# First full version of a FiLM-conditioned transformer block in raw Bass: weight-folding setup, attention stage and MLP stage, each in its own block

A Trainium2 kernel in raw Bass, reviewed for correctness before it was run.

## The reference

~~~python
import numpy as np
import jax
import jax.numpy as jnp
def _softmax(x, axis=-1):
    return jax.nn.softmax(x, axis=axis)
def _gelu(x):
    return jax.nn.gelu(x, approximate=True)
def _silu(x):
    return jax.nn.silu(x)
def _sigmoid(x):
    return jax.nn.sigmoid(x)
def _layernorm(x, axis=-1, eps=1e-05):
    m = jnp.mean(x, axis=axis, keepdims=True)
    v = jnp.var(x, axis=axis, keepdims=True)
    return (x - m) / jnp.sqrt(v + eps)
def _scatter_add(tgt, idx, src, axis=0):
    return tgt.at[idx].add(src)
def _segment_sum(src, seg, n):
    return jax.ops.segment_sum(src, seg, n)
kernel_name = 'mk_cond_seq_d1_seqx_r2_5cddd0'
def setup_inputs(seed: int=0):
    np.random.seed(seed)
    _w = jnp.asarray
    def _rec_inputs():
        import jax
        import jax.numpy as jnp
        _rk = jax.random.key(seed)
        x = 7.22e-05 + 1 * jax.random.normal(jax.random.fold_in(_rk, 1), (64, 128, 512), jnp.float32)
        _lenS = 128 - jax.random.randint(jax.random.fold_in(_rk, 7), (64,), 0, max(1, 128 // 4) + 1, jnp.int32)
        _lenS2 = 128 - jax.random.randint(jax.random.fold_in(_rk, 8), (64,), 0, max(1, 128 // 4) + 1, jnp.int32)
        cond_1024 = 0.0061147 + 1.02565 * jax.random.normal(jax.random.fold_in(_rk, 11), (64, 512), jnp.float32)
        return (x, cond_1024)
    x, cond_1024 = _rec_inputs()
    def _L0_cond_setup():
        import jax, jax.numpy as jnp
        import numpy as np
        DIM = 512
        MLP_RATIO = 4
        EPS = 1e-06
        def rmsnorm(x, w):
            return x * jax.lax.rsqrt(jnp.mean(x * x, axis=-1, keepdims=True) + EPS) * w
        def film(x, cond, w, b):
            ss = cond @ w + b
            scale, shift = jnp.split(ss, 2, axis=-1)
            return x * (1.0 + scale[:, None, :]) + shift[:, None, :]
        key = jax.random.key(seed)
        ks = jax.random.split(key, 16)
        B, N, D = (4, 1024, DIM)
        H = D * MLP_RATIO
        s = lambda fan_in: 1.0 / np.sqrt(fan_in)
        return {'x': jax.random.normal(ks[0], (B, N, D), jnp.float32), 'cond': jax.random.normal(ks[1], (B, D), jnp.float32), 'norm1_w': jnp.ones((D,), jnp.float32), 'film1_w': jax.random.normal(ks[2], (D, 2 * D), jnp.float32) * s(D), 'film1_b': jnp.zeros((2 * D,), jnp.float32), 'q_w': jax.random.normal(ks[3], (D, D), jnp.float32) * s(D), 'q_b': jnp.zeros((D,), jnp.float32), 'k_w': jax.random.normal(ks[4], (D, D), jnp.float32) * s(D), 'k_b': jnp.zeros((D,), jnp.float32), 'v_w': jax.random.normal(ks[5], (D, D), jnp.float32) * s(D), 'v_b': jnp.zeros((D,), jnp.float32), 'proj_w': jax.random.normal(ks[6], (D, D), jnp.float32) * s(D), 'proj_b': jnp.zeros((D,), jnp.float32), 'norm2_w': jnp.ones((D,), jnp.float32), 'film2_w': jax.random.normal(ks[7], (D, 2 * D), jnp.float32) * s(D), 'film2_b': jnp.zeros((2 * D,), jnp.float32), 'mlp_w1': jax.random.normal(ks[8], (D, H), jnp.float32) * s(D), 'mlp_b1': jnp.zeros((H,), jnp.float32), 'mlp_w2': jax.random.normal(ks[9], (H, D), jnp.float32) * s(H), 'mlp_b2': jnp.zeros((D,), jnp.float32)}
    _L0_cond_all = _L0_cond_setup()
    _L0_cond_in = {k: v for k, v in _L0_cond_all.items() if k in ('norm1_w', 'film1_w', 'film1_b', 'q_w', 'q_b', 'k_w', 'k_b', 'v_w', 'v_b', 'proj_w', 'proj_b', 'norm2_w', 'film2_w', 'film2_b', 'mlp_w1', 'mlp_b1', 'mlp_w2', 'mlp_b2')}
    del _L0_cond_all
    return {'x': x, 'cond_1024': cond_1024, 'L0_cond_norm1_w': _L0_cond_in['norm1_w'], 'L0_cond_film1_w': _L0_cond_in['film1_w'], 'L0_cond_film1_b': _L0_cond_in['film1_b'], 'L0_cond_q_w': _L0_cond_in['q_w'], 'L0_cond_q_b': _L0_cond_in['q_b'], 'L0_cond_k_w': _L0_cond_in['k_w'], 'L0_cond_k_b': _L0_cond_in['k_b'], 'L0_cond_v_w': _L0_cond_in['v_w'], 'L0_cond_v_b': _L0_cond_in['v_b'], 'L0_cond_proj_w': _L0_cond_in['proj_w'], 'L0_cond_proj_b': _L0_cond_in['proj_b'], 'L0_cond_norm2_w': _L0_cond_in['norm2_w'], 'L0_cond_film2_w': _L0_cond_in['film2_w'], 'L0_cond_film2_b': _L0_cond_in['film2_b'], 'L0_cond_mlp_w1': _L0_cond_in['mlp_w1'], 'L0_cond_mlp_b1': _L0_cond_in['mlp_b1'], 'L0_cond_mlp_w2': _L0_cond_in['mlp_w2'], 'L0_cond_mlp_b2': _L0_cond_in['mlp_b2']}
def reference(x, cond_1024, L0_cond_norm1_w, L0_cond_film1_w, L0_cond_film1_b, L0_cond_q_w, L0_cond_q_b, L0_cond_k_w, L0_cond_k_b, L0_cond_v_w, L0_cond_v_b, L0_cond_proj_w, L0_cond_proj_b, L0_cond_norm2_w, L0_cond_film2_w, L0_cond_film2_b, L0_cond_mlp_w1, L0_cond_mlp_b1, L0_cond_mlp_w2, L0_cond_mlp_b2):
    import jax
    import jax.numpy as jnp
    def _L0_cond_ref(x, cond, norm1_w, film1_w, film1_b, q_w, q_b, k_w, k_b, v_w, v_b, proj_w, proj_b, norm2_w, film2_w, film2_b, mlp_w1, mlp_b1, mlp_w2, mlp_b2):
        import jax, jax.numpy as jnp
        import numpy as np
        DIM = 512
        MLP_RATIO = 4
        EPS = 1e-06
        def rmsnorm(x, w):
            return x * jax.lax.rsqrt(jnp.mean(x * x, axis=-1, keepdims=True) + EPS) * w
        def film(x, cond, w, b):
            ss = cond @ w + b
            scale, shift = jnp.split(ss, 2, axis=-1)
            return x * (1.0 + scale[:, None, :]) + shift[:, None, :]
        B, N, D = x.shape
        x_in = x
        h = film(rmsnorm(x, norm1_w), cond, film1_w, film1_b)
        Q = h @ q_w + q_b
        K = h @ k_w + k_b
        V = h @ v_w + v_b
        scores = jnp.einsum('bnd,bmd->bnm', Q, K) * D ** (-0.5)
        attn = jax.nn.softmax(scores, axis=-1)
        out = jnp.einsum('bnm,bmd->bnd', attn, V)
        x = x_in + (out @ proj_w + proj_b)
        x_in = x
        h = film(rmsnorm(x, norm2_w), cond, film2_w, film2_b)
        h = jax.nn.gelu(h @ mlp_w1 + mlp_b1, approximate=False) @ mlp_w2 + mlp_b2
        return x_in + h
    x = _L0_cond_ref(x, cond_1024, L0_cond_norm1_w, L0_cond_film1_w, L0_cond_film1_b, L0_cond_q_w, L0_cond_q_b, L0_cond_k_w, L0_cond_k_b, L0_cond_v_w, L0_cond_v_b, L0_cond_proj_w, L0_cond_proj_b, L0_cond_norm2_w, L0_cond_film2_w, L0_cond_film2_b, L0_cond_mlp_w1, L0_cond_mlp_b1, L0_cond_mlp_w2, L0_cond_mlp_b2)
    return x
_drawn_inputs = setup_inputs
def setup_inputs(seed=0):
    import zlib
    import numpy as np
    out = dict(_drawn_inputs(seed))
    spreads = {'L0_cond_norm1_w': (1.0, 0.2),
     'L0_cond_film1_b': (0.0, 0.1),
     'L0_cond_q_b': (0.0, 0.1),
     'L0_cond_k_b': (0.0, 0.1),
     'L0_cond_v_b': (0.0, 0.1),
     'L0_cond_proj_b': (0.0, 0.1),
     'L0_cond_norm2_w': (1.0, 0.2),
     'L0_cond_film2_b': (0.0, 0.1),
     'L0_cond_mlp_b1': (0.0, 0.1),
     'L0_cond_mlp_b2': (0.0, 0.1)}
    factors = {}
    for name, (base, spread) in spreads.items():
        noise = np.random.default_rng([zlib.crc32(name.encode()), seed]).standard_normal(out[name].shape)
        drawn = base * np.exp(spread * noise) if base else spread * noise
        out[name] = jnp.asarray(drawn.astype(out[name].dtype))
    for name, factor in factors.items():
        out[name] = (out[name] * factor).astype(out[name].dtype)
    return out
~~~

## The kernel

A first version; none has passed the check yet.

The kernel folds `q_w`·`k_w`ᵀ and `v_w`·`proj_w` into two matrices once, then runs attention and the MLP over 16 groups of four batch rows. Large products use high and low float32r parts with three matmuls per product to stay close to fp32. Each engine runs its own loop over pairs of groups, and monotone semaphores let the normalisation of group n+1 overlap the matmuls of group n. Three blocks run in sequence, with `x2` in DRAM carrying the residual from attention to the MLP.

~~~python
from contextlib import ExitStack
import concourse.bass as bass
from concourse import mybir
F32 = mybir.dt.float32
F32R = mybir.dt.float32r
ACT = mybir.ActivationFunctionType
ALU = mybir.AluOpType
AX_X = mybir.AxisListType.X
P = 128
EPS = 1e-6
class Shapes:
    def __init__(self, x, w1):
        self.B, self.N, self.D = x.shape
        self.H = w1.shape[1]
        assert self.N == P and self.D % P == 0
        self.KD = self.D // P
        self.KH = self.H // P
        self.GB = 4
        self.TOK = self.GB * P
        self.GROUPS = self.B // self.GB
        self.PAIRS = self.GROUPS // 2
def column_map(s):
    at, out = 0, {}
    for name, n in (("n1", s.KD), ("f1b", 2 * s.KD), ("bq", s.KD), ("bk", s.KD), ("bv", s.KD),
                    ("n2", s.KD), ("f2b", 2 * s.KD), ("b1", s.KH)):
        out[name] = (at, at + n)
        at += n
    return out, at
def split3(hi_a, lo_a, hi_b, lo_b):
    return ((hi_a, hi_b), (hi_a, lo_b), (lo_a, hi_b))
def setup_stage(nc, s, dram, keep, cmap):
    KD, D = s.KD, s.D
    with ExitStack() as ctx:
        def sb(name, shape, dt=F32):
            return ctx.enter_context(nc.sbuf_tensor(name, shape, dt))
        def sem(name):
            return ctx.enter_context(nc.semaphore(name))
        wqT, wkT, wvT, wp = (sb(n, [P, KD, D]) for n in ("wqT", "wkT", "wvT", "wp"))
        f1w, f2w = (sb(n, [P, KD, 2 * D]) for n in ("f1w", "f2w"))
        condT = sb("condT", [P, KD, s.B])
        bv_wide = sb("bv_wide", [P, KD, P])
        bp_wide = sb("bp_wide", [P, D])
        scale_bias = sb("scale_bias", [P, 2, KD])
        prod = ctx.enter_context(nc.psum_tensor("prod", [P, 4, D], F32))
        vec = ctx.enter_context(nc.psum_tensor("vec", [P, D], F32))
        film = ctx.enter_context(nc.psum_tensor("film", [P, 2, 2 * KD, s.B], F32))
        loads = ("cols", "condT", "wqT", "wkT", "wvT", "wp", "f1w", "f2w", "bp", "b2")
        loaded = {n: sem("loaded_" + n) for n in loads}
        ident_zero, ident_done, ones_done = sem("ident_zero"), sem("ident_done"), sem("ones_done")
        bv_ready = sem("bv_ready")
        prod_full = [sem(f"prod_full{r}") for r in range(4)]
        prod_hi = [sem(f"prod_hi{r}") for r in range(4)]
        prod_lo = [sem(f"prod_lo{r}") for r in range(4)]
        vec_full, row_full, vec_read, row_read = sem("vec_full"), sem("row_full"), sem("vec_read"), sem("row_read")
        film_full = [sem("film_full0"), sem("film_full1")]
        one_plus, bias_products, coef_done = sem("one_plus"), sem("bias_products"), sem("coef_done")
        def col(name):
            a, b = cmap[name]
            return keep["cols"][:, a:b]
        block = ctx.enter_context(nc.Block())
        @block.sync
        def _(sp):
            def chunked(name):
                return dram[name].rearrange("(k p) n -> p k n", p=P)
            sp.dma_start(wqT[:], chunked("wqT")).then_inc(loaded["wqT"], 16)
            sp.dma_start(wkT[:], chunked("wkT")).then_inc(loaded["wkT"], 16)
            sp.dma_start(keep["cols"][:], dram["cols"]).then_inc(loaded["cols"], 16)
            sp.dma_start(wvT[:], chunked("wvT")).then_inc(loaded["wvT"], 16)
            sp.dma_start(wp[:], chunked("wp")).then_inc(loaded["wp"], 16)
            sp.dma_start(condT[:], chunked("condT")).then_inc(loaded["condT"], 16)
            sp.dma_start(f1w[:], chunked("f1w")).then_inc(loaded["f1w"], 16)
            sp.dma_start(bp_wide[:], dram["rows"][0:1, :].broadcast_to([P, D])).then_inc(loaded["bp"], 16)
            sp.dma_start(keep["b2_wide"][:], dram["rows"][1:2, :].broadcast_to([P, D])).then_inc(loaded["b2"], 16)
            sp.dma_start(f2w[:], chunked("f2w")).then_inc(loaded["f2w"], 16)
        @block.gpsimd
        def _(pool):
            nc.gpsimd.memset(keep["ident"][:], 0.0).then_inc(ident_zero, 1)
            pool.wait_ge(ident_zero, 1)
            nc.gpsimd.affine_select(out=keep["ident"][:], in_=keep["ident"][:], compare_op=ALU.not_equal, fill=1.0,
                                    base=0, pattern=[[-1, P]], channel_multiplier=1).then_inc(ident_done, 1)
            nc.gpsimd.memset(keep["ones"][:], 1.0).then_inc(ones_done, 1)
            nc.gpsimd.memset(keep["minus_half"][:], -0.5).then_inc(ones_done, 1)
        @block.tensor
        def _(pe):
            pe.wait_ge(loaded["wqT"], 16)
            pe.wait_ge(loaded["wkT"], 16)
            for m in range(KD):
                for k in range(KD):
                    mm = pe.matmul(prod[:, m, :], wqT[:, k, m * P:(m + 1) * P], wkT[:, k, :],
                                   start=k == 0, stop=k == KD - 1)
                mm.then_inc(prod_full[m], 1)
            pe.wait_ge(loaded["cols"], 16)
            for v, (w, b) in enumerate(((wkT, "bq"), (wqT, "bk"))):
                for m in range(KD):
                    for k in range(KD):
                        mm = pe.matmul(vec[:, v * KD + m:v * KD + m + 1], w[:, k, m * P:(m + 1) * P],
                                       col(b)[:, k:k + 1], start=k == 0, stop=k == KD - 1)
            mm.then_inc(vec_full, 1)
            pe.wait_ge(loaded["wvT"], 16)
            pe.wait_ge(loaded["wp"], 16)
            for m in range(KD):
                pe.wait_ge(prod_lo[m], 1)
                for k in range(KD):
                    mm = pe.matmul(prod[:, m, :], wvT[:, k, m * P:(m + 1) * P], wp[:, k, :],
                                   start=k == 0, stop=k == KD - 1)
                mm.then_inc(prod_full[m], 1)
            pe.wait_ge(bv_ready, 1)
            pe.wait_ge(vec_read, 2)
            for k in range(KD):
                mm = pe.matmul(vec[:], bv_wide[:, k, :], wp[:, k, :], start=k == 0, stop=k == KD - 1)
            mm.then_inc(row_full, 1)
            pe.wait_ge(loaded["condT"], 16)
            for f, (w, name) in enumerate(((f1w, "f1w"), (f2w, "f2w"))):
                pe.wait_ge(loaded[name], 16)
                for j in range(2 * KD):
                    for k in range(KD):
                        mm = pe.matmul(film[:, f, j, :], w[:, k, j * P:(j + 1) * P], condT[:, k, :],
                                       start=k == 0, stop=k == KD - 1)
                mm.then_inc(film_full[f], 1)
        @block.scalar
        def _(act):
            for w, hi in enumerate((keep["qk_hi"], keep["vp_hi"])):
                for m in range(KD):
                    act.wait_ge(prod_full[m], w + 1)
                    nc.scalar.copy(hi[:, m, :], prod[:, m, :]).then_inc(prod_hi[m], 1)
        @block.vector
        def _(dve):
            def low_parts(w, hi, lo):
                for m in range(KD):
                    dve.wait_ge(prod_hi[m], w + 1)
                    dve.tensor_tensor(lo[:, m, :], prod[:, m, :], hi[:, m, :].bitcast(F32),
                                      ALU.subtract).then_inc(prod_lo[m], 1)
            low_parts(0, keep["qk_hi"], keep["qk_lo"])
            dve.wait_ge(loaded["cols"], 16)
            for k in range(KD):
                last = dve.tensor_copy(bv_wide[:, k, :], col("bv")[:, k:k + 1].broadcast_to([P, P]))
            last.then_inc(bv_ready, 1)
            dve.wait_ge(vec_full, 1)
            dve.tensor_copy(keep["wk_bq"][:], vec[:, 0:KD]).then_inc(vec_read, 1)
            dve.tensor_copy(keep["wq_bk"][:], vec[:, KD:2 * KD]).then_inc(vec_read, 1)
            dve.tensor_tensor_reduce(keep["bq_bk_terms"][:], col("bq"), col("bk"), 1.0, 0.0, ALU.mult, ALU.add,
                                     keep["bq_bk"][:]).then_inc(bias_products, 1)
            for f, (b, n) in enumerate((("f1b", "n1"), ("f2b", "n2"))):
                dve.tensor_scalar(scale_bias[:, f, :], col(b)[:, 0:KD], 1.0, None, ALU.add).then_inc(one_plus, 1)
            low_parts(1, keep["vp_hi"], keep["vp_lo"])
            dve.wait_ge(row_full, 1)
            dve.wait_ge(loaded["bp"], 16)
            dve.tensor_tensor(keep["attn_bias"][:], vec[:], bp_wide[:], ALU.add).then_inc(row_read, 1)
            dve.wait_ge(one_plus, 2)
            for f, (b, n) in enumerate((("f1b", "n1"), ("f2b", "n2"))):
                dve.wait_ge(film_full[f], 1)
                for k in range(KD):
                    dve.tensor_scalar(keep["film"][f][:, k, :], film[:, f, k, :], scale_bias[:, f, k:k + 1],
                                      col(n)[:, k:k + 1], ALU.add, ALU.mult).then_inc(coef_done, 1)
                    dve.tensor_scalar(keep["film"][f][:, KD + k, :], film[:, f, KD + k, :],
                                      col(b)[:, KD + k:KD + k + 1], None, ALU.add).then_inc(coef_done, 1)
def attention_stage(nc, s, x_dram, x2_dram, keep):
    KD, GB, TOK, D = s.KD, s.GB, s.TOK, s.D
    SCALE = float(D) ** -0.5
    with ExitStack() as ctx:
        def sb(name, shape, dt=F32):
            return ctx.enter_context(nc.sbuf_tensor(name, shape, dt))
        def ps(name, shape):
            return ctx.enter_context(nc.psum_tensor(name, shape, F32))
        def sem(name):
            return ctx.enter_context(nc.semaphore("a_" + name))
        def sems(name, n):
            return [sem(f"{name}{i}") for i in range(n)]
        x_in = [sb(f"ax_in{p}", [P, GB, D]) for p in range(2)]
        x_norm = [sb(f"ax_norm{r}", [P, D]) for r in range(2)]
        square = sb("a_square", [P, D])
        sumsq, rstd = sb("a_sumsq", [P, GB]), sb("a_rstd", [P, GB])
        coef = sb("a_coef", [P, 2 * KD, GB])
        h = [sb(f"ah{p}", [P, KD, TOK]) for p in range(2)]
        h_hi = [sb(f"ah_hi{p}", [P, KD, TOK], F32R) for p in range(2)]
        h_lo = [sb(f"ah_lo{p}", [P, KD, TOK], F32R) for p in range(2)]
        key_bias = sb("a_key_bias", [P, TOK])
        g = sb("a_g", [P, KD, TOK])
        v_hi, v_lo = sb("av_hi", [P, GB, D], F32R), sb("av_lo", [P, GB, D], F32R)
        probs = sb("a_probs", [P, GB, P])
        top, bias, den, rden = (sb("a_" + n, [P, GB]) for n in ("top", "exp_bias", "den", "rden"))
        pT_hi, pT_lo = sb("apT_hi", [P, TOK], F32R), sb("apT_lo", [P, TOK], F32R)
        ring = [ps(f"a_ring{r}", [P, D]) for r in range(4)]
        turn = [ps(f"a_turn{r}", [P, KD, P]) for r in range(2)]
        score = ps("a_score", [P, GB, P])
        pT = ps("a_pT", [P, TOK])
        x_loaded, x2_stored = sems("x_loaded", 2), sems("x2_stored", 2)
        summed, mean_done, rstd_done = sem("summed"), sem("mean_done"), sem("rstd_done")
        normed, biased = sem("normed"), sem("biased")
        turn_full, turn_read = sems("turn_full", 2), sems("turn_read", 2)
        coef_ready, h_hi_done, h_lo_done, key_bias_done = (
            sem(n) for n in ("coef_ready", "h_hi_done", "h_lo_done", "key_bias_done"))
        ring_full, ring_read = sems("ring_full", 4), sems("ring_read", 4)
        v_hi_done, scored, top_done, bias_done, exp_done = (
            sem(n) for n in ("v_hi_done", "scored", "top_done", "bias_done", "exp_done"))
        pT_full, pT_hi_done, pT_read, rden_done = (
            sem(n) for n in ("pT_full", "pT_hi_done", "pT_read", "rden_done"))
        x_groups = x_dram.rearrange("(g b) t d -> g t b d", b=GB)
        x2_groups = x2_dram.rearrange("(g b) t d -> g t b d", b=GB)
        block = ctx.enter_context(nc.Block())
        def pairs(engine, body, first=None):
            if first:
                first()
            with engine.Fori(0, s.PAIRS - 1) as i:
                for p in range(2):
                    body(2 * i + p, p, i, True)
            i = s.PAIRS - 1
            for p in range(2):
                body(2 * i + p, p, i, p == 0)
        @block.sync
        def _(sp):
            def load(n, p):
                sp.dma_start(x_in[p][:], x_groups[n]).then_inc(x_loaded[p], 16)
            def group(n, p, i, _, more):
                for b in range(GB):
                    sp.wait_ge(ring_read[b], 3 * n + 3)
                sp.dma_start(x2_groups[n], x_in[p][:]).then_inc(x2_stored[p], 16)
                sp.wait_ge(x2_stored[p], 16 * i + 16)
                if more:
                    load(n + 2, p)
            load(0, 0)
            load(1, 1)
            with sp.Fori(0, s.PAIRS - 1) as i:
                for p in range(2):
                    group(2 * i + p, p, i, True, True)
            for p in range(2):
                group(2 * (s.PAIRS - 1) + p, p, s.PAIRS - 1, True, False)
        @block.gpsimd
        def _(pool):
            def norm(n, p):
                pool.wait_ge(summed, GB * n + GB)
                nc.gpsimd.tensor_scalar(rstd[:], sumsq[:], 1.0 / D, EPS, ALU.mult, ALU.add).then_inc(mean_done, 1)
                pool.wait_ge(mean_done, n + 1)
                nc.gpsimd.tensor_tensor(rstd[:], rstd[:], keep["minus_half"][:].broadcast_to([P, GB]),
                                        ALU.pow).then_inc(rstd_done, 1)
                pool.wait_ge(normed, GB * n + GB)
                for b in range(GB):
                    last = nc.gpsimd.tensor_tensor(x_in[p][:, b, :], x_in[p][:, b, :], keep["attn_bias"][:], ALU.add)
                last.then_inc(biased, 1)
            def group(n, p, i, more):
                if more:
                    norm(n + 1, 1 - p)
            pairs(pool, group, lambda: norm(0, 0))
        def transpose_x(pe, n, b):
            r = b % 2
            pe.wait_ge(normed, GB * n + b + 1)
            pe.wait_ge(turn_read[r], 2 * n + b // 2)
            for k in range(KD):
                mm = pe.transpose(turn[r][:, k, :], x_norm[r][:, k * P:(k + 1) * P], keep["ident"][:])
            mm.then_inc(turn_full[r], 1)
        @block.tensor
        def _(pe):
            def g_product(n, p):
                pe.wait_ge(h_hi_done, GB * n + GB)
                pe.wait_ge(h_lo_done, GB * n + GB)
                for j in range(KD):
                    pe.wait_ge(ring_read[j], 3 * n)
                    steps = [t for k in range(KD) for t in split3(
                        keep["qk_hi"][:, k, j * P:(j + 1) * P], keep["qk_lo"][:, k, j * P:(j + 1) * P],
                        h_hi[p][:, k, :], h_lo[p][:, k, :])]
                    for t, (a, m) in enumerate(steps):
                        mm = pe.matmul(ring[j][:], a, m, start=t == 0, stop=t == len(steps) - 1)
                    mm.then_inc(ring_full[j], 1)
            def v_product(n, p, b):
                pe.wait_ge(ring_read[b], 3 * n + 1)
                tok = slice(b * P, (b + 1) * P)
                steps = [t for k in range(KD) for t in split3(
                    h_hi[p][:, k, tok], h_lo[p][:, k, tok], keep["vp_hi"][:, k, :], keep["vp_lo"][:, k, :])]
                for t, (a, m) in enumerate(steps):
                    mm = pe.matmul(ring[b][:], a, m, start=t == 0, stop=t == len(steps) - 1)
                mm.then_inc(ring_full[b], 1)
            def scores(n, p):
                for j in range(KD):
                    pe.wait_ge(ring_read[j], 3 * n + 1)
                pe.wait_ge(key_bias_done, KD * n + KD)
                pe.wait_ge(exp_done, GB * n)
                for b in range(GB):
                    tok = slice(b * P, (b + 1) * P)
                    for k in range(KD):
                        pe.matmul(score[:, b, :], g[:, k, tok], h[p][:, k, tok], start=k == 0, stop=False)
                    mm = pe.matmul(score[:, b, :], key_bias[:, tok], keep["ones"][:], start=False, stop=True)
                mm.then_inc(scored, 1)
            def transpose_probs(n):
                pe.wait_ge(exp_done, GB * n + GB)
                pe.wait_ge(pT_read, n)
                for b in range(GB):
                    mm = pe.transpose(pT[:, b * P:(b + 1) * P], probs[:, b, :], keep["ident"][:])
                mm.then_inc(pT_full, 1)
            def output(n, b):
                pe.wait_ge(pT_read, n + 1)
                pe.wait_ge(ring_read[b], 3 * n + 2)
                tok = slice(b * P, (b + 1) * P)
                for t, (a, m) in enumerate(split3(pT_hi[:, tok], pT_lo[:, tok], v_hi[:, b, :], v_lo[:, b, :])):
                    mm = pe.matmul(ring[b][:], a, m, start=t == 0, stop=t == 2)
                mm.then_inc(ring_full[b], 1)
            def first():
                for b in range(GB):
                    transpose_x(pe, 0, b)
            def group(n, p, i, more):
                g_product(n, p)
                v_product(n, p, 0)
                scores(n, p)
                if more:
                    transpose_x(pe, n + 1, 0)
                    transpose_x(pe, n + 1, 1)
                v_product(n, p, 1)
                if more:
                    transpose_x(pe, n + 1, 2)
                    transpose_x(pe, n + 1, 3)
                v_product(n, p, 2)
                transpose_probs(n)
                v_product(n, p, 3)
                for b in range(GB):
                    output(n, b)
            pairs(pe, group, first)
        @block.scalar
        def _(act):
            def sum_squares(n, p, i_load, b):
                if b == 0:
                    act.wait_ge(x_loaded[p], 16 * i_load + 16)
                    act.wait_ge(rstd_done, n)
                nc.scalar.activation(square[:], x_in[p][:, b, :], ACT.Square,
                                     accum_out=sumsq[:, b:b + 1]).then_inc(summed, 1)
            def h_high(n, p, b):
                act.wait_ge(turn_read[b % 2], 2 * n + b // 2 + 1)
                nc.scalar.copy(h_hi[p][:, :, b * P:(b + 1) * P], h[p][:, :, b * P:(b + 1) * P]).then_inc(h_hi_done, 1)
            def v_high(n, b):
                act.wait_ge(ring_full[b], 3 * n + 2)
                nc.scalar.copy(v_hi[:, b, :], ring[b][:]).then_inc(v_hi_done, 1)
            def first():
                for b in range(GB):
                    sum_squares(0, 0, 0, b)
                for b in range(GB):
                    h_high(0, 0, b)
            def group(n, p, i, more):
                for j in range(KD):
                    act.wait_ge(ring_full[j], 3 * n + 1)
                    nc.scalar.activation(g[:, j, :], ring[j][:], ACT.Identity,
                                         bias=keep["wk_bq"][:, j:j + 1]).then_inc(ring_read[j], 1)
                    if more:
                        sum_squares(n + 1, 1 - p, i + p, j)
                v_high(n, 0)
                act.wait_ge(bias_done, n + 1)
                for b in range(GB):
                    nc.scalar.activation(probs[:, b, :], score[:, b, :], ACT.Exp, bias=bias[:, b:b + 1], scale=SCALE,
                                         accum_out=den[:, b:b + 1]).then_inc(exp_done, 1)
                if more:
                    h_high(n + 1, 1 - p, 0)
                    h_high(n + 1, 1 - p, 1)
                v_high(n, 1)
                if more:
                    h_high(n + 1, 1 - p, 2)
                    h_high(n + 1, 1 - p, 3)
                v_high(n, 2)
                act.wait_ge(pT_full, n + 1)
                nc.scalar.copy(pT_hi[:], pT[:]).then_inc(pT_hi_done, 1)
                v_high(n, 3)
            pairs(act, group, first)
        @block.vector
        def _(dve):
            def normalize(n, p, b):
                dve.wait_ge(rstd_done, n + 1)
                if b >= 2:
                    dve.wait_ge(turn_full[b % 2], 2 * n + b // 2)
                dve.tensor_scalar(x_norm[b % 2][:], x_in[p][:, b, :], rstd[:, b:b + 1], None,
                                  ALU.mult).then_inc(normed, 1)
            def take_coef(n):
                dve.tensor_copy(coef[:], keep["film"][0][:, :, bass.ds(GB * n, GB)]).then_inc(coef_ready, 1)
                dve.wait_ge(coef_ready, n + 1)
            def modulate(n, p, b):
                dve.wait_ge(turn_full[b % 2], 2 * n + b // 2 + 1)
                for k in range(KD):
                    last = dve.tensor_scalar(h[p][:, k, b * P:(b + 1) * P], turn[b % 2][:, k, :], coef[:, k, b:b + 1],
                                             coef[:, KD + k, b:b + 1], ALU.mult, ALU.add)
                last.then_inc(turn_read[b % 2], 1)
            def h_low(n, p, b):
                dve.wait_ge(h_hi_done, GB * n + b + 1)
                tok = slice(b * P, (b + 1) * P)
                dve.tensor_tensor(h_lo[p][:, :, tok], h[p][:, :, tok], h_hi[p][:, :, tok].bitcast(F32),
                                  ALU.subtract).then_inc(h_lo_done, 1)
            def key_terms(n, p):
                dve.wait_ge(turn_read[1], 2 * n + 2)
                dve.tensor_scalar(key_bias[:], h[p][:, 0, :], keep["wq_bk"][:, 0:1], keep["bq_bk"][:],
                                  ALU.mult, ALU.add).then_inc(key_bias_done, 1)
                for k in range(1, KD):
                    dve.wait_ge(key_bias_done, KD * n + k)
                    dve.scalar_tensor_tensor(key_bias[:], h[p][:, k, :], keep["wq_bk"][:, k:k + 1], key_bias[:],
                                             ALU.mult, ALU.add).then_inc(key_bias_done, 1)
            def v_low(n, b):
                dve.wait_ge(v_hi_done, GB * n + b + 1)
                dve.tensor_tensor(v_lo[:, b, :], ring[b][:], v_hi[:, b, :].bitcast(F32),
                                  ALU.subtract).then_inc(ring_read[b], 1)
            def first():
                normalize(0, 0, 0)
                normalize(0, 0, 1)
                take_coef(0)
                for b in range(GB):
                    modulate(0, 0, b)
                    if b + 2 < GB:
                        normalize(0, 0, b + 2)
                for b in range(GB):
                    h_low(0, 0, b)
                key_terms(0, 0)
            def group(n, p, i, more):
                q = 1 - p
                if more:
                    normalize(n + 1, q, 0)
                    normalize(n + 1, q, 1)
                v_low(n, 0)
                dve.wait_ge(scored, n + 1)
                dve.tensor_reduce(top[:], score[:], AX_X, ALU.max).then_inc(top_done, 1)
                dve.wait_ge(top_done, n + 1)
                dve.tensor_scalar(bias[:], top[:], -SCALE, None, ALU.mult).then_inc(bias_done, 1)
                if more:
                    take_coef(n + 1)
                    modulate(n + 1, q, 0)
                    normalize(n + 1, q, 2)
                    modulate(n + 1, q, 1)
                    normalize(n + 1, q, 3)
                    h_low(n + 1, q, 0)
                    h_low(n + 1, q, 1)
                v_low(n, 1)
                if more:
                    modulate(n + 1, q, 2)
                    modulate(n + 1, q, 3)
                    h_low(n + 1, q, 2)
                    h_low(n + 1, q, 3)
                v_low(n, 2)
                dve.wait_ge(exp_done, GB * n + GB)
                dve.reciprocal(rden[:], den[:]).then_inc(rden_done, 1)
                dve.wait_ge(pT_hi_done, n + 1)
                dve.tensor_tensor(pT_lo[:], pT[:], pT_hi[:].bitcast(F32), ALU.subtract).then_inc(pT_read, 1)
                v_low(n, 3)
                if more:
                    key_terms(n + 1, q)
                dve.wait_ge(rden_done, n + 1)
                dve.wait_ge(biased, n + 1)
                for b in range(GB):
                    dve.wait_ge(ring_full[b], 3 * n + 3)
                    dve.scalar_tensor_tensor(x_in[p][:, b, :], ring[b][:], rden[:, b:b + 1], x_in[p][:, b, :],
                                             ALU.mult, ALU.add).then_inc(ring_read[b], 1)
            pairs(dve, group, first)
def mlp_stage(nc, s, w1_dram, w2_dram, x2_dram, out_dram, keep):
    KD, KH, GB, TOK, D, H = s.KD, s.KH, s.GB, s.TOK, s.D, s.H
    with ExitStack() as ctx:
        def sb(name, shape, dt=F32):
            return ctx.enter_context(nc.sbuf_tensor(name, shape, dt))
        def ps(name, shape):
            return ctx.enter_context(nc.psum_tensor(name, shape, F32))
        def sem(name):
            return ctx.enter_context(nc.semaphore("m_" + name))
        def sems(name, n):
            return [sem(f"{name}{i}") for i in range(n)]
        w1_hi, w1_lo = sb("w1_hi", [P, KD, H], F32R), sb("w1_lo", [P, KD, H], F32R)
        w2_hi, w2_lo = sb("w2_hi", [P, KH, D], F32R), sb("w2_lo", [P, KH, D], F32R)
        x_in = [sb(f"mx_in{p}", [P, GB, D]) for p in range(2)]
        x_norm = [sb(f"mx_norm{r}", [P, D]) for r in range(2)]
        square = sb("m_square", [P, D])
        sumsq, rstd = sb("m_sumsq", [P, GB]), sb("m_rstd", [P, GB])
        coef = sb("m_coef", [P, 2 * KD, GB])
        h = [sb(f"mh{r}", [P, KD, P]) for r in range(2)]
        h_hi = [sb(f"mh_hi{p}", [P, KD, TOK], F32R) for p in range(2)]
        h_lo = [sb(f"mh_lo{p}", [P, KD, TOK], F32R) for p in range(2)]
        act_full = [sb(f"m_act{r}", [P, TOK]) for r in range(2)]
        act_hi = [sb(f"m_act_hi{r}", [P, TOK], F32R) for r in range(2)]
        act_lo = [sb(f"m_act_lo{r}", [P, TOK], F32R) for r in range(2)]
        hidden = [ps(f"m_hidden{r}", [P, TOK]) for r in range(2)]
        turn = [ps(f"m_turn{r}", [P, KD, P]) for r in range(2)]
        total = [ps(f"m_total{b}", [P, D]) for b in range(GB)]
        w_loaded, w_hi_done, w_lo_done = sems("w_loaded", 2), sem("w_hi_done"), sems("w_lo_done", 2)
        x_loaded, stored = sems("x_loaded", 2), sems("stored", 2)
        summed, mean_done, rstd_done = sem("summed"), sem("mean_done"), sem("rstd_done")
        normed, biased = sem("normed"), sem("biased")
        turn_full, turn_read = sems("turn_full", 2), sems("turn_read", 2)
        coef_ready, h_hi_done, h_lo_done = sem("coef_ready"), sem("h_hi_done"), sem("h_lo_done")
        hidden_full, hidden_read = sems("hidden_full", 2), sems("hidden_read", 2)
        act_hi_done, act_lo_done, act_used = sems("act_hi_done", 2), sems("act_lo_done", 2), sems("act_used", 2)
        total_full, total_read = sems("total_full", GB), sems("total_read", GB)
        TURN_AT = [5 + 2 * b for b in range(GB)]
        PIECE = GB * D
        pieces = [(w1_hi, w1_lo, w1_dram, k, H) for k in range(KD)]
        per = PIECE // D
        pieces += [(w2_hi, w2_lo, w2_dram, c, None) for c in range(KH // per)]
        def part(w, c, wide):
            if wide:
                return w[:, c, :]
            return w[:, c * per:(c + 1) * per, :].rearrange("p k n -> p (k n)")
        x2_groups = x2_dram.rearrange("(g b) t d -> g t b d", b=GB)
        out_groups = out_dram.rearrange("(g b) t d -> g t b d", b=GB)
        block = ctx.enter_context(nc.Block())
        def pairs(engine, body, first=None):
            if first:
                first()
            with engine.Fori(0, s.PAIRS - 1) as i:
                for p in range(2):
                    body(2 * i + p, p, i, True)
            i = s.PAIRS - 1
            for p in range(2):
                body(2 * i + p, p, i, p == 0)
        @block.sync
        def _(sp):
            for t, (_, _, w, c, wide) in enumerate(pieces):
                r = t % 2
                if t >= 2:
                    sp.wait_ge(w_lo_done[r], t // 2)
                src = w[c * P:(c + 1) * P, :] if wide else \
                    w[c * per * P:(c + 1) * per * P, :].rearrange("(k p) n -> p k n", p=P)
                dst = x_in[r][:].rearrange("p b d -> p (b d)") if wide else x_in[r][:]
                sp.dma_start(dst, src).then_inc(w_loaded[r], 16)
            def load(n, p):
                sp.dma_start(x_in[p][:], x2_groups[n]).then_inc(x_loaded[p], 16)
            def group(n, p, i, more):
                for b in range(GB):
                    sp.wait_ge(total_read[b], n + 1)
                sp.dma_start(out_groups[n], x_in[p][:]).then_inc(stored[p], 16)
                sp.wait_ge(stored[p], 16 * i + 16)
                if more:
                    load(n + 2, p)
            for p in range(2):
                sp.wait_ge(w_lo_done[p], len(pieces) // 2)
                load(p, p)
            with sp.Fori(0, s.PAIRS - 1) as i:
                for p in range(2):
                    group(2 * i + p, p, i, True)
            for p in range(2):
                group(2 * (s.PAIRS - 1) + p, p, s.PAIRS - 1, False)
        @block.gpsimd
        def _(pool):
            def norm(n, p):
                pool.wait_ge(summed, GB * n + GB)
                nc.gpsimd.tensor_scalar(rstd[:], sumsq[:], 1.0 / D, EPS, ALU.mult, ALU.add).then_inc(mean_done, 1)
                pool.wait_ge(mean_done, n + 1)
                nc.gpsimd.tensor_tensor(rstd[:], rstd[:], keep["minus_half"][:].broadcast_to([P, GB]),
                                        ALU.pow).then_inc(rstd_done, 1)
                pool.wait_ge(normed, GB * n + GB)
                for b in range(GB):
                    last = nc.gpsimd.tensor_tensor(x_in[p][:, b, :], x_in[p][:, b, :], keep["b2_wide"][:], ALU.add)
                last.then_inc(biased, 1)
            def group(n, p, i, more):
                if more:
                    norm(n + 1, 1 - p)
            pairs(pool, group, lambda: norm(0, 0))
        @block.tensor
        def _(pe):
            def transpose_x(n, b):
                r = b % 2
                pe.wait_ge(normed, GB * n + b + 1)
                pe.wait_ge(turn_read[r], 2 * n + b // 2)
                for k in range(KD):
                    mm = pe.transpose(turn[r][:, k, :], x_norm[r][:, k * P:(k + 1) * P], keep["ident"][:])
                mm.then_inc(turn_full[r], 1)
            def up(n, p, j):
                if j == 0:
                    pe.wait_ge(h_hi_done, GB * n + GB)
                    pe.wait_ge(h_lo_done, GB * n + GB)
                r = j % 2
                pe.wait_ge(hidden_read[r], KH // 2 * n + j // 2)
                steps = [t for k in range(KD) for t in split3(
                    w1_hi[:, k, j * P:(j + 1) * P], w1_lo[:, k, j * P:(j + 1) * P], h_hi[p][:, k, :], h_lo[p][:, k, :])]
                for t, (a, m) in enumerate(steps):
                    mm = pe.matmul(hidden[r][:], a, m, start=t == 0, stop=t == len(steps) - 1)
                mm.then_inc(hidden_full[r], 1)
            def down(n, j):
                r, use = j % 2, KH // 2 * n + j // 2
                pe.wait_ge(act_hi_done[r], use + 1)
                for b in range(GB):
                    tok = slice(b * P, (b + 1) * P)
                    if j == 0:
                        pe.wait_ge(total_read[b], n)
                    pe.matmul(total[b][:], act_hi[r][:, tok], w2_hi[:, j, :], start=j == 0, stop=False)
                    pe.matmul(total[b][:], act_hi[r][:, tok], w2_lo[:, j, :], start=False, stop=False)
                pe.wait_ge(act_lo_done[r], use + 1)
                for b in range(GB):
                    mm = pe.matmul(total[b][:], act_lo[r][:, b * P:(b + 1) * P], w2_hi[:, j, :],
                                   start=False, stop=j == KH - 1)
                    if j == KH - 1:
                        mm.then_inc(total_full[b], 1)
                if j < KH - 1:
                    mm.then_inc(act_used[r], 1)
            def first():
                for r in range(2):
                    pe.wait_ge(w_lo_done[r], len(pieces) // 2)
                for b in range(GB):
                    transpose_x(0, b)
            def group(n, p, i, more):
                up(n, p, 0)
                for j in range(KH):
                    if j + 1 < KH:
                        up(n, p, j + 1)
                    down(n, j)
                    if more and j in TURN_AT:
                        transpose_x(n + 1, TURN_AT.index(j))
            pairs(pe, group, first)
        @block.scalar
        def _(act):
            for t, (hi, _, _, c, wide) in enumerate(pieces):
                act.wait_ge(w_loaded[t % 2], 16 * (t // 2) + 16)
                nc.scalar.copy(part(hi, c, wide), x_in[t % 2][:].rearrange("p b d -> p (b d)")).then_inc(w_hi_done, 1)
            def sum_squares(n, p, i_load):
                act.wait_ge(x_loaded[p], 16 * i_load + 16)
                act.wait_ge(rstd_done, n)
                for b in range(GB):
                    nc.scalar.activation(square[:], x_in[p][:, b, :], ACT.Square,
                                         accum_out=sumsq[:, b:b + 1]).then_inc(summed, 1)
            def h_high(n, p, b):
                act.wait_ge(turn_read[b % 2], 2 * n + b // 2 + 1)
                nc.scalar.copy(h_hi[p][:, :, b * P:(b + 1) * P], h[b % 2][:]).then_inc(h_hi_done, 1)
            def gelu(n, j):
                r, use = j % 2, KH // 2 * n + j // 2
                act.wait_ge(hidden_full[r], use + 1)
                if r == 0:
                    act.wait_ge(act_used[0], use)
                elif j == 1:
                    act.wait_ge(total_full[GB - 1], n)
                else:
                    act.wait_ge(act_used[1], (KH // 2 - 1) * n + j // 2)
                b1 = keep["cols"][:, keep["b1_at"] + j:keep["b1_at"] + j + 1]
                nc.scalar.activation(act_hi[r][:], hidden[r][:], ACT.Gelu, bias=b1).then_inc(act_hi_done[r], 1)
                nc.scalar.activation(act_full[r][:], hidden[r][:], ACT.Gelu, bias=b1).then_inc(hidden_read[r], 1)
            def first():
                sum_squares(0, 0, 0)
                for b in range(GB):
                    h_high(0, 0, b)
            def group(n, p, i, more):
                for j in range(KH):
                    gelu(n, j)
                    if more and j == 3:
                        sum_squares(n + 1, 1 - p, i + p)
                    if more and j - 2 in TURN_AT:
                        h_high(n + 1, 1 - p, TURN_AT.index(j - 2))
            pairs(act, group, first)
        @block.vector
        def _(dve):
            for t, (hi, lo, _, c, wide) in enumerate(pieces):
                dve.wait_ge(w_hi_done, t + 1)
                dve.tensor_tensor(part(lo, c, wide), x_in[t % 2][:].rearrange("p b d -> p (b d)"),
                                  part(hi, c, wide).bitcast(F32), ALU.subtract).then_inc(w_lo_done[t % 2], 1)
            def normalize(n, p, b):
                dve.wait_ge(rstd_done, n + 1)
                if b >= 2:
                    dve.wait_ge(turn_full[b % 2], 2 * n + b // 2)
                dve.tensor_scalar(x_norm[b % 2][:], x_in[p][:, b, :], rstd[:, b:b + 1], None,
                                  ALU.mult).then_inc(normed, 1)
            def take_coef(n):
                dve.tensor_copy(coef[:], keep["film"][1][:, :, bass.ds(GB * n, GB)]).then_inc(coef_ready, 1)
                dve.wait_ge(coef_ready, n + 1)
            def modulate(n, b):
                dve.wait_ge(turn_full[b % 2], 2 * n + b // 2 + 1)
                for k in range(KD):
                    last = dve.tensor_scalar(h[b % 2][:, k, :], turn[b % 2][:, k, :], coef[:, k, b:b + 1],
                                             coef[:, KD + k, b:b + 1], ALU.mult, ALU.add)
                last.then_inc(turn_read[b % 2], 1)
            def h_low(n, p, b):
                dve.wait_ge(h_hi_done, GB * n + b + 1)
                tok = slice(b * P, (b + 1) * P)
                dve.tensor_tensor(h_lo[p][:, :, tok], h[b % 2][:], h_hi[p][:, :, tok].bitcast(F32),
                                  ALU.subtract).then_inc(h_lo_done, 1)
            def first():
                normalize(0, 0, 0)
                normalize(0, 0, 1)
                take_coef(0)
                for b in range(GB):
                    modulate(0, b)
                    if b + 2 < GB:
                        normalize(0, 0, b + 2)
                    h_low(0, 0, b)
            def group(n, p, i, more):
                for j in range(KH):
                    r, use = j % 2, KH // 2 * n + j // 2
                    dve.wait_ge(hidden_read[r], use + 1)
                    dve.tensor_tensor(act_lo[r][:], act_full[r][:], act_hi[r][:].bitcast(F32),
                                      ALU.subtract).then_inc(act_lo_done[r], 1)
                    if more and j == TURN_AT[0] - 1:
                        normalize(n + 1, 1 - p, 0)
                        normalize(n + 1, 1 - p, 1)
                        take_coef(n + 1)
                    if more and j - 1 in TURN_AT:
                        b = TURN_AT.index(j - 1)
                        modulate(n + 1, b)
                        if b + 2 < GB:
                            normalize(n + 1, 1 - p, b + 2)
                    if more and j - 2 in TURN_AT:
                        h_low(n + 1, 1 - p, TURN_AT.index(j - 2))
                dve.wait_ge(biased, n + 1)
                for b in range(GB):
                    dve.wait_ge(total_full[b], n + 1)
                    dve.tensor_tensor(x_in[p][:, b, :], total[b][:], x_in[p][:, b, :],
                                      ALU.add).then_inc(total_read[b], 1)
            pairs(dve, group, first)
def cond_block_kernel(nc, x, cols, rows, condT, wqT, wkT, wvT, wp, f1w, f2w, w1, w2, out, x2):
    s = Shapes(x, w1)
    cmap, _ = column_map(s)
    with ExitStack() as ctx:
        def sb(name, shape, dt=F32):
            return ctx.enter_context(nc.sbuf_tensor(name, shape, dt))
        keep = {
            "cols": sb("cols", [P, cols.shape[1]]),
            "ident": sb("ident", [P, P]),
            "minus_half": sb("minus_half", [P, 1]),
            "b2_wide": sb("b2_wide", [P, s.D]),
            "film": [sb(f"film_coef{f}", [P, 2 * s.KD, s.B]) for f in range(2)],
            "b1_at": cmap["b1"][0],
        }
        with ExitStack() as attn:
            def asb(name, shape, dt=F32):
                return attn.enter_context(nc.sbuf_tensor(name, shape, dt))
            keep |= {
                "ones": asb("ones", [P, P]),
                "attn_bias": asb("attn_bias", [P, s.D]),
                "wk_bq": asb("wk_bq", [P, s.KD]),
                "wq_bk": asb("wq_bk", [P, s.KD]),
                "bq_bk": asb("bq_bk", [P, 1]),
                "bq_bk_terms": asb("bq_bk_terms", [P, s.KD]),
            }
            keep |= {n: asb(n, [P, s.KD, s.D], F32R) for n in ("qk_hi", "qk_lo", "vp_hi", "vp_lo")}
            dram = {"cols": cols, "rows": rows, "condT": condT, "wqT": wqT, "wkT": wkT, "wvT": wvT, "wp": wp,
                    "f1w": f1w, "f2w": f2w}
            setup_stage(nc, s, dram, keep, cmap)
            attention_stage(nc, s, x, x2, keep)
        mlp_stage(nc, s, w1, w2, x2, out, keep)
def kernel(**inputs):
    import numpy as np
    import concourse.bacc as bacc
    from concourse.bass_utils import run_bass_kernel_spmd
    def get(name):
        return np.asarray(inputs["L0_cond_" + name])
    def columns(v):
        return v.reshape(-1, P).T
    packed = np.concatenate([columns(get(n)) for n in (
        "norm1_w", "film1_b", "q_b", "k_b", "v_b", "norm2_w", "film2_b", "mlp_b1")], axis=1)
    arrays = {
        "x": np.asarray(inputs["x"]),
        "cols": packed,
        "rows": np.stack([get("proj_b"), get("mlp_b2")]),
        "condT": np.asarray(inputs["cond_1024"]).T,
        "wqT": get("q_w").T, "wkT": get("k_w").T, "wvT": get("v_w").T, "wp": get("proj_w"),
        "f1w": get("film1_w"), "f2w": get("film2_w"), "w1": get("mlp_w1"), "w2": get("mlp_w2"),
    }
    arrays = {f"{k}_dram": np.ascontiguousarray(v) for k, v in arrays.items()}
    nc = bacc.Bacc("TRN2", target_bir_lowering=False, num_devices=1)
    args = [nc.dram_tensor(k, v.shape, mybir.dt.from_np(v.dtype), kind="ExternalInput").ap()
            for k, v in arrays.items()]
    shape = arrays["x_dram"].shape
    out = nc.dram_tensor("out_dram", shape, F32, kind="ExternalOutput").ap()
    x2 = nc.dram_tensor("x2_scratch", shape, F32, kind="Internal").ap()
    cond_block_kernel(nc, *args, out, x2)
    result = run_bass_kernel_spmd(nc, [arrays], core_ids=[0])
    return result.results[0]["out_dram"]
~~~

## The check

The check is the build for the chip, then a run in the instruction-level simulator with its race detector on. The run must end, and the outputs must be finite and agree with the reference within bounds. The ways it can end:

A. it passes
B. a data race: two accesses to the same memory (SBUF, PSUM or DRAM) that nothing orders, a PSUM bank conflict among them
C. a semaphore race: a wait that different increments can meet, or an increment or clear that is not ordered with a wait and can change what the wait sees
D. deadlock or hang: instructions wait on each other for ever, whether the build finds the cycle, the simulator stops, or the run times out
E. NaN or inf turns up in an output or on the way
F. wrong values: finite, but they differ from the reference by more than the check allows
G. a read of memory that was never written or still holds another tile's data, or an access out of bounds
H. the build refuses the kernel: no space, an operand or instruction that the hardware rules do not allow, or a check of the builder such as low-precision accumulation
I. the chip stops the program with an error

## The review, before the run

**Space.** The MLP stage is the largest. Its weights take 131072 B per partition, `x_in` 16384, `h_hi` and `h_lo` 32768, the activation tiles 12288, and the rest about 10.4 KB. The outer tiles add about 6.9 KB, so the total is near 209.8 KB. The Trainium skill's SBUF page leaves about 208 KiB (212992 B), so it fits with roughly 3 KB spare. PSUM uses 7, 8 and 8 banks in the three stages, and each accumulator is bank-aligned.

**Setup, PSUM.** `prod[m]` goes PE, ACT (`prod_hi`), DVE (`prod_lo`), then PE again behind `pe.wait_ge(prod_lo[m], 1)`. `vec` is rewritten only after `pe.wait_ge(vec_read, 2)`. The two halves of `film` are separate banks. Safe.

**Setup, loads.** There are ten DMAs. `cols`, `condT`, `wqT`, `wkT`, `wvT`, `wp`, `f1w`, `f2w` and `bp` each have a `wait_ge(..., 16)` on PE or DVE. `loaded["b2"]` has none in any stage.
- The DMA fills `keep["b2_wide"]`, which Pool reads in the MLP stage: `nc.gpsimd.tensor_tensor(x_in[p]..., keep["b2_wide"][:], ALU.add)`.
- An engine barrier at block end orders the issue of the DMA, not its landing.
- The later `f2w` load on the same queue is awaited. The skill's DMA page says completion is not FIFO per issuing engine, so that wait covers `b2` only on the SDMA engines that the `f2w` load uses.
- The semaphore is also released with sixteen increments that no wait has observed. If its number is cleared with no order after those increments, the same omission could be reported as a semaphore race.

The other unawaited semaphores (`ident_done`, `ones_done`, `row_read`, `coef_done`, `bias_products`) are raised by engine instructions, which the block's end should cover.

**Attention, ring banks.** `ring_read[b]` rises three times per group: ACT after g, DVE in `v_low`, DVE in the final add. PE waits for 3n, 3n+1 and 3n+2, and SP for 3n+3. ACT and DVE both increment it, but each increment follows the previous one through PE's `ring_full`. Safe.

**Attention, other buffers.**
- `turn` and `x_norm`: two uses per group. `turn_read` at 2n+b//2 and `turn_full` at 2n+b//2 guard reuse.
- `score`: PE waits `exp_done` 4n, which follows DVE's `top` through `bias_done`.
- `sumsq` and `rstd`: ACT waits `rstd_done`; Pool waits `normed` 4n+4 before the next overwrite.
- `pT`, `v_hi`, `g`, `h_hi`: each reuse lies behind a later PE product in program order.
- Same-engine reads after writes (`top`, `key_bias`, `coef`, `rden`) have their own waits.
- `x_in`: the store is awaited before `load(n + 2, p)`, and the last stores are awaited too.

**MLP.** Eight pieces alternate over two staging tiles, guarded by `w_lo_done[r]` at t//2. `act_used[0]` gains 8 per group. `act_used[1]` gains 7, because j=15 raises `total_full`. The waits `use`, `total_full[GB-1] >= n` and `7n + j//2` match this. `h[b%2]` is rewritten only after `h_low(b)` has awaited ACT's copy. Total banks wait for `total_read[b] >= n`.

**Deadlock.** Followed over one group in both stages. ACT's square sums at j=3, DVE's normalise at 4, PE's transpose at 5, modulate at 6 and `h_high` at 7 form no cycle. The peeled last pair uses `more = p == 0` consistently on Pool, PE, ACT and DVE.

**Values.** Folding, bias placement and packed column order match the reference. The per-query `key_bias` is constant along the softmax axis and so harmless. The max is subtracted before Exp. Gelu with three-term float32r products should be accurate enough.

**Build.** Power on GpSimd `tensor_tensor` and the positional order of `tensor_tensor_reduce` and `tensor_reduce` are not settled by the code.

The place that deserves the least trust is the `b2_wide` load. It passes only if something also orders that DMA's landing.

Chances: A 23%, B 38%, C 21%, D 4%, E 2%, F 3%, G 2%, H 6%, I 1%.

Forecast: B

## The result

The version failed with a data race.

~~~text
RaceCondition: Single-core race (core 0)
WRITE(a_square) without proper synchronization with prior op WRITE(a_square) which is Activation instruction #9, but this WRITE is only synchronized with Activation instructions through #8.
Prior Instruction I-1230 : ACT Activation wait:S[a_rstd_done]>=0 out=[dt.float32@a_square_set:[[512, 128], [1, 512]], dt.float32@a_sumsq_set:[[4, 128], [1, 1]]] in=[dt.float32@ax_in0_set:[[2048, 128], [1, 512]], 0, 1, 0] func=ActivationFunctionType.Square  update:S[a_summed]++1
Current Instruction I-1231 : ACT Activation out=[dt.float32@a_square_set:[[512, 128], [1, 512]], dt.float32@a_sumsq_set+1:[[4, 128], [1, 1]]] in=[dt.float32@ax_in0_set+512:[[2048, 128], [1, 512]], 0, 1, 0] func=ActivationFunctionType.Square  update:S[a_summed]++1
~~~

## The repair

A later version passed the same check. Against the failing version:

~~~diff
--- before.py
+++ after.py
@@ -80,6 +80,7 @@
                                     base=0, pattern=[[-1, P]], channel_multiplier=1).then_inc(ident_done, 1)
             nc.gpsimd.memset(keep["ones"][:], 1.0).then_inc(ones_done, 1)
             nc.gpsimd.memset(keep["minus_half"][:], -0.5).then_inc(ones_done, 1)
+            nc.gpsimd.memset(keep["eps_sum"][:], EPS * D).then_inc(ones_done, 1)
         @block.tensor
         def _(pe):
             pe.wait_ge(loaded["wqT"], 16)
@@ -185,7 +186,7 @@
         score = ps("a_score", [P, GB, P])
         pT = ps("a_pT", [P, TOK])
         x_loaded, x2_stored = sems("x_loaded", 2), sems("x2_stored", 2)
-        summed, mean_done, rstd_done = sem("summed"), sem("mean_done"), sem("rstd_done")
+        summed, eps_added, rstd_done = sem("summed"), sem("eps_added"), sem("rstd_done")
         normed, biased = sem("normed"), sem("biased")
         turn_full, turn_read = sems("turn_full", 2), sems("turn_read", 2)
         coef_ready, h_hi_done, h_lo_done, key_bias_done = (
@@ -229,8 +230,9 @@
         def _(pool):
             def norm(n, p):
                 pool.wait_ge(summed, GB * n + GB)
-                nc.gpsimd.tensor_scalar(rstd[:], sumsq[:], 1.0 / D, EPS, ALU.mult, ALU.add).then_inc(mean_done, 1)
-                pool.wait_ge(mean_done, n + 1)
+                nc.gpsimd.tensor_tensor(rstd[:], sumsq[:], keep["eps_sum"][:].broadcast_to([P, GB]),
+                                        ALU.add).then_inc(eps_added, 1)
+                pool.wait_ge(eps_added, n + 1)
                 nc.gpsimd.tensor_tensor(rstd[:], rstd[:], keep["minus_half"][:].broadcast_to([P, GB]),
                                         ALU.pow).then_inc(rstd_done, 1)
                 pool.wait_ge(normed, GB * n + GB)
@@ -319,6 +321,7 @@
                 if b == 0:
                     act.wait_ge(x_loaded[p], 16 * i_load + 16)
                     act.wait_ge(rstd_done, n)
+                act.wait_ge(summed, GB * n + b)
                 nc.scalar.activation(square[:], x_in[p][:, b, :], ACT.Square,
                                      accum_out=sumsq[:, b:b + 1]).then_inc(summed, 1)
             def h_high(n, p, b):
@@ -362,8 +365,8 @@
                 dve.wait_ge(rstd_done, n + 1)
                 if b >= 2:
                     dve.wait_ge(turn_full[b % 2], 2 * n + b // 2)
-                dve.tensor_scalar(x_norm[b % 2][:], x_in[p][:, b, :], rstd[:, b:b + 1], None,
-                                  ALU.mult).then_inc(normed, 1)
+                dve.tensor_scalar(x_norm[b % 2][:], x_in[p][:, b, :], rstd[:, b:b + 1], float(D) ** 0.5,
+                                  ALU.mult, ALU.mult).then_inc(normed, 1)
             def take_coef(n):
                 dve.tensor_copy(coef[:], keep["film"][0][:, :, bass.ds(GB * n, GB)]).then_inc(coef_ready, 1)
                 dve.wait_ge(coef_ready, n + 1)
@@ -469,7 +472,7 @@
         total = [ps(f"m_total{b}", [P, D]) for b in range(GB)]
         w_loaded, w_hi_done, w_lo_done = sems("w_loaded", 2), sem("w_hi_done"), sems("w_lo_done", 2)
         x_loaded, stored = sems("x_loaded", 2), sems("stored", 2)
-        summed, mean_done, rstd_done = sem("summed"), sem("mean_done"), sem("rstd_done")
+        summed, eps_added, rstd_done = sem("summed"), sem("eps_added"), sem("rstd_done")
         normed, biased = sem("normed"), sem("biased")
         turn_full, turn_read = sems("turn_full", 2), sems("turn_read", 2)
         coef_ready, h_hi_done, h_lo_done = sem("coef_ready"), sem("h_hi_done"), sem("h_lo_done")
@@ -528,8 +531,9 @@
         def _(pool):
             def norm(n, p):
                 pool.wait_ge(summed, GB * n + GB)
-                nc.gpsimd.tensor_scalar(rstd[:], sumsq[:], 1.0 / D, EPS, ALU.mult, ALU.add).then_inc(mean_done, 1)
-                pool.wait_ge(mean_done, n + 1)
+                nc.gpsimd.tensor_tensor(rstd[:], sumsq[:], keep["eps_sum"][:].broadcast_to([P, GB]),
+                                        ALU.add).then_inc(eps_added, 1)
+                pool.wait_ge(eps_added, n + 1)
                 nc.gpsimd.tensor_tensor(rstd[:], rstd[:], keep["minus_half"][:].broadcast_to([P, GB]),
                                         ALU.pow).then_inc(rstd_done, 1)
                 pool.wait_ge(normed, GB * n + GB)
@@ -600,6 +604,7 @@
                 act.wait_ge(x_loaded[p], 16 * i_load + 16)
                 act.wait_ge(rstd_done, n)
                 for b in range(GB):
+                    act.wait_ge(summed, GB * n + b)
                     nc.scalar.activation(square[:], x_in[p][:, b, :], ACT.Square,
                                          accum_out=sumsq[:, b:b + 1]).then_inc(summed, 1)
             def h_high(n, p, b):
@@ -639,8 +644,8 @@
                 dve.wait_ge(rstd_done, n + 1)
                 if b >= 2:
                     dve.wait_ge(turn_full[b % 2], 2 * n + b // 2)
-                dve.tensor_scalar(x_norm[b % 2][:], x_in[p][:, b, :], rstd[:, b:b + 1], None,
-                                  ALU.mult).then_inc(normed, 1)
+                dve.tensor_scalar(x_norm[b % 2][:], x_in[p][:, b, :], rstd[:, b:b + 1], float(D) ** 0.5,
+                                  ALU.mult, ALU.mult).then_inc(normed, 1)
             def take_coef(n):
                 dve.tensor_copy(coef[:], keep["film"][1][:, :, bass.ds(GB * n, GB)]).then_inc(coef_ready, 1)
                 dve.wait_ge(coef_ready, n + 1)
@@ -697,6 +702,7 @@
             "cols": sb("cols", [P, cols.shape[1]]),
             "ident": sb("ident", [P, P]),
             "minus_half": sb("minus_half", [P, 1]),
+            "eps_sum": sb("eps_sum", [P, 1]),
             "b2_wide": sb("b2_wide", [P, s.D]),
             "film": [sb(f"film_coef{f}", [P, 2 * s.KD, s.B]) for f in range(2)],
             "b1_at": cmap["b1"][0],
~~~

## Which parts matter

Each of these was run through the same check:

- only the part of the repair at lines 322 to 366 (from `nc.scalar.activation(square[:], x_in[p][:, b, :], ACT.Square,`) of the failing version: failed with a data race ("RaceCondition: Single-core race (core 0) / WRITE(m_square) without proper synchronization with prior op WRITE(m_square) which is Activation instruction #353, but this WRITE is only synchronized with Activation instructions through #351. / Prior Instruction I-3938 : ACT Activation wait:S[m_rstd_done]>=0 out=[dt.float32@m_square_set:[[512, 128], [1, 512]], dt.float32@m_sumsq_set:[[4, 128], [1, 1]]] in=[dt.float32@mx_in0_set:[[2048, 128], [1, 512]], 0, 1, 0] func=ActivationFunctionType.Square  update:S[m_summed]++1")
- only the part of the repair at lines 642 to 700 (from `dve.tensor_scalar(x_norm[b % 2][:], x_in[p][:, b, :], rstd[:, b:b + 1]`) of the failing version: failed with a data race, as before
- the repair without its part at lines 83 to 83 (from `@block.tensor`) of the failing version: read memory that it had not written, or went out of bounds ("RuntimeError: Attempt to read data for sbuf tensor eps_sum (id: 9) accessed memory that's uninitialized")
- the repair without its part at lines 188 to 233 (from `summed, mean_done, rstd_done = sem("summed"), sem("mean_done"), sem("r`) of the failing version: gave wrong values ("output 0 (64, 128, 512): relative error 1.631e+01 (under 2e-2 is asked for); farthest at (55, 116, 222): -201.35777282714844 for -0.05237770080566406")
- the repair without its part at lines 322 to 366 (from `nc.scalar.activation(square[:], x_in[p][:, b, :], ACT.Square,`) of the failing version: failed with a data race, as before

## Why

**The fault.** In the attention stage every call of `sum_squares` writes the full sums-of-squares scratch: `nc.scalar.activation(square[:], x_in[p][:, b, :], ACT.Square,`. There is one `square` tile ("a_square") for all four values of `b`. The waits stand under `if b == 0:`, so for `b` = 1, 2 and 3 nothing makes ScalarE wait for the previous Square to complete. Each Square raises `summed`, but only Pool waits on it.

**How the message arises.** The setup stage issues eight ScalarE copies (two results times KD = 4), which are instructions #1 to #8. The attention stage's `first()` then calls `sum_squares(0, 0, 0, b)` for four `b`. Its first Square is #9, which fits "wait:S[a_rstd_done]>=0" and an input at offset 0 of `ax_in0`. The current instruction reads `ax_in0` at +512, which is `b` = 1. It carries no wait, so its known order ends at #8, before the Square whose output it overwrites. This is a write after a write on one engine.

From one group to the next the order did exist. At `b == 0`, `act.wait_ge(rstd_done, n)` follows Pool's `pool.wait_ge(summed, GB * n + GB)` of the group before. The later groups interleave the four Squares with the `g` activations behind `ring_full[j]`. That wait does not depend on the new Squares, so by reading the gap recurs there.

**The MLP stage has the same gap.** Its waits stand before the `for b` loop. With only the part at lines 322 to 366 applied, the check moves on and reports `m_square`, #353. The count agrees: 8 in setup, 8 in attention's `first()`, 15 groups of 21 and one of 13, and 8 weight copies make 352. So #353 is the first MLP Square. "Through #351" fits as well: `load(0, 0)` waits for `w_lo_done[0]` at 4, which is piece `t` = 6, and that subtraction waited for the seventh copy, #351.

**What removes it.** `act.wait_ge(summed, GB * n + b)`, added before both Squares. Only these Squares raise `summed`, and exactly 4n + b of them precede the waiter, so the value means that every earlier one has completed. The awaited increment lies earlier in the same engine's program, so the wait cannot block itself. It is a real ordering and not a way round the checker. What it orders, though, are writes to a tile that no instruction reads.

The runs support this. The repair without its part at 322 to 366 fails with the race as before, and that part alone clears the attention stage. That part also holds the attention `float(D) ** 0.5` factor, so the wait is singled out by reading. The MLP wait was not run alone.

**What has nothing to do with it.** `eps_sum`, `eps_added` and the `float(D) ** 0.5` factor are one algebraic change: √D·(sumsq + D·EPS)^−0.5 equals (sumsq/D + EPS)^−0.5. Their lines depend on each other. Without the memset, `eps_sum` is read uninitialised. Without lines 188 to 233, attention keeps the old Pool formula but gains the √512 factor, and the values are wrong.

That last run got as far as comparing values with the old attention `tensor_scalar` in place, so the old Pool form there causes no race. A version with the two waits alone is not run. Why the Pool formula was changed is not settled by the evidence.

## On a chip

Harm on a chip is unlikely, and the objection is probably the checker's alone. By the code nothing reads `square`, and the four accumulator outputs go to different columns of `sumsq`, so it does not matter which Square lands last. The Trainium skill's page "ScalarE: Activation LUTs" does say that back-to-back ACTIVATEs overlap by about 93 ns, so two neighbouring Squares are not strictly separate in time; no run on a chip is shown.

## The review in hindsight

The letter was right, but the place was not. The forecast rested on the `b2_wide` load, "The place that deserves the least trust". The later version passed with that load still unawaited, so this check does not object to it; that does not show that anything orders the load's landing on a chip.

The gap lies next to the line "Same-engine reads after writes (`top`, `key_bias`, `coef`, `rden`) have their own waits." That line is true, but it covers reads after writes, and no line of the review asks what orders the four same-engine writes to `square`. `square` is in no list: the line on "`sumsq` and `rstd`" covers the accumulator output of the same activation but not its main output.

Reading would have shown it. `square = sb("a_square", [P, D])` is a single tile with no index, the activation writes `square[:]` for four `b`, and the only waits in `sum_squares` stand under `if b == 0:`. The MLP copy has the same form with its waits outside the loop.

The counts of `act_used`, `w_lo_done` and `total_read` were followed correctly, and nothing above contradicts the space estimate.

## What to carry to other kernels

In raw Bass with the race detector on, list every output of every instruction, including a scratch output that is written only because the instruction must have one. Where one tile is written again by the same engine, look for a wait on the earlier write's completion; program order did not satisfy the check here. When a wait sits before a loop or under `if b == 0`, ask what orders iterations 1 onward, and apply the answer to every stage that repeats the pattern: with only the part at lines 322 to 366 applied, the same kind of race was reported in the MLP stage.
